# Last-batch tail: direct on-chip normalisation of the final two attention quarters, split output accumulation, and a second PSUM ring for the late score matmuls

A Trainium2 kernel in raw Bass, reviewed for correctness before it was run.

## The reference

~~~python
import numpy as np
import jax
import jax.numpy as jnp
def _softmax(x, axis=-1):
    return jax.nn.softmax(x, axis=axis)
def _gelu(x):
    return jax.nn.gelu(x, approximate=True)
def _silu(x):
    return jax.nn.silu(x)
def _sigmoid(x):
    return jax.nn.sigmoid(x)
def _layernorm(x, axis=-1, eps=1e-05):
    m = jnp.mean(x, axis=axis, keepdims=True)
    v = jnp.var(x, axis=axis, keepdims=True)
    return (x - m) / jnp.sqrt(v + eps)
def _scatter_add(tgt, idx, src, axis=0):
    return tgt.at[idx].add(src)
def _segment_sum(src, seg, n):
    return jax.ops.segment_sum(src, seg, n)
kernel_name = 'mk_prb_d1_jaxref_r4_ac90a2'
def setup_inputs(seed: int=0):
    np.random.seed(seed)
    _w = jnp.asarray
    def _L0_attn_setup():
        import jax, jax.numpy as jnp
        import numpy as np
        EMBED_DIM = 256
        NUM_HEADS = 16
        HEAD_DIM = EMBED_DIM // NUM_HEADS
        B, T = (2, 512)
        key = jax.random.key(seed)
        ks = jax.random.split(key, 7)
        s = 0.02
        return {'x': jax.random.normal(ks[0], (B, T, EMBED_DIM), dtype=jnp.float32), 'Wq': jax.random.normal(ks[1], (EMBED_DIM, EMBED_DIM), dtype=jnp.float32) * s, 'bq': jax.random.normal(ks[2], (EMBED_DIM,), dtype=jnp.float32) * s, 'Wkv': jax.random.normal(ks[3], (2 * HEAD_DIM, EMBED_DIM), dtype=jnp.float32) * s, 'bkv': jax.random.normal(ks[4], (2 * HEAD_DIM,), dtype=jnp.float32) * s, 'Wo': jax.random.normal(ks[5], (EMBED_DIM, EMBED_DIM), dtype=jnp.float32) * s, 'bo': jax.random.normal(ks[6], (EMBED_DIM,), dtype=jnp.float32) * s}
    _L0_attn_in = _L0_attn_setup()
    def _L0_ffn_setup():
        import jax, jax.numpy as jnp
        import numpy as np
        from jax import lax
        TOP_K = 1
        key = jax.random.key(seed)
        ks = jax.random.split(key, 9)
        B, N, C = (4, 512, 256)
        E, L, R = (6, 100, 16)
        return {'feats': jax.random.normal(ks[0], (B, N, C), jnp.float32), 'A': jax.random.normal(ks[1], (E, L, R), jnp.float32) * 0.05, 'B': jax.random.normal(ks[2], (E, R, C), jnp.float32) * 0.05, 'w_gate': jax.random.normal(ks[3], (C, E), jnp.float32) * 0.02, 'wt_w': jax.random.normal(ks[4], (C, C), jnp.float32) * (1.0 / np.sqrt(C)), 'wt_b': jax.random.normal(ks[5], (C,), jnp.float32) * 0.01, 'wd_w': jax.random.normal(ks[6], (C, C), jnp.float32) * (1.0 / np.sqrt(C)), 'wd_b': jax.random.normal(ks[7], (C,), jnp.float32) * 0.01, 'scale': jnp.full((1,), 0.001, jnp.float32)}
    _L0_ffn_in = _L0_ffn_setup()
    _d = {'L0_attn_x': _L0_attn_in['x'], 'L0_attn_Wq': _L0_attn_in['Wq'], 'L0_attn_bq': _L0_attn_in['bq'], 'L0_attn_Wkv': _L0_attn_in['Wkv'], 'L0_attn_bkv': _L0_attn_in['bkv'], 'L0_attn_Wo': _L0_attn_in['Wo'], 'L0_attn_bo': _L0_attn_in['bo'], 'L0_ffn_A': _L0_ffn_in['A'], 'L0_ffn_B': _L0_ffn_in['B'], 'L0_ffn_w_gate': _L0_ffn_in['w_gate'], 'L0_ffn_wt_w': _L0_ffn_in['wt_w'], 'L0_ffn_wt_b': _L0_ffn_in['wt_b'], 'L0_ffn_wd_w': _L0_ffn_in['wd_w'], 'L0_ffn_wd_b': _L0_ffn_in['wd_b'], 'L0_ffn_scale': _L0_ffn_in['scale']}
    _x0 = _d['L0_attn_x']
    _d['L0_attn_x'] = jax.random.normal(jax.random.fold_in(jax.random.key(seed), 1), (16, 512, 256), dtype=_x0.dtype)
    del _x0
    return _d
def reference(L0_attn_x, L0_attn_Wq, L0_attn_bq, L0_attn_Wkv, L0_attn_bkv, L0_attn_Wo, L0_attn_bo, L0_ffn_A, L0_ffn_B, L0_ffn_w_gate, L0_ffn_wt_w, L0_ffn_wt_b, L0_ffn_wd_w, L0_ffn_wd_b, L0_ffn_scale):
    def _L0_attn_ref(x, Wq, bq, Wkv, bkv, Wo, bo):
        import jax, jax.numpy as jnp
        import numpy as np
        EMBED_DIM = 256
        NUM_HEADS = 16
        HEAD_DIM = EMBED_DIM // NUM_HEADS
        B, T = (2, 512)
        bsz, tgt_len, _ = x.shape
        scaling = HEAD_DIM ** (-0.5)
        q = (jnp.einsum('bte,oe->bto', x, Wq) + bq) * scaling
        kv = jnp.einsum('bte,oe->bto', x, Wkv) + bkv
        k, v = (kv[..., :HEAD_DIM], kv[..., HEAD_DIM:])
        qr = q.reshape(bsz, NUM_HEADS * tgt_len, HEAD_DIM)
        attn_weights = jnp.einsum('brd,bsd->brs', qr, k)
        attn_probs = jax.nn.softmax(attn_weights, axis=-1)
        attn_output = jnp.einsum('brs,bsd->brd', attn_probs, v)
        attn_output = attn_output.reshape(bsz, NUM_HEADS, tgt_len, HEAD_DIM)
        attn_output = attn_output.transpose(0, 2, 1, 3).reshape(bsz, tgt_len, EMBED_DIM)
        out = jnp.einsum('bte,oe->bto', attn_output, Wo) + bo
        return out
    def _L0_ffn_ref(feats, A, B, w_gate, wt_w, wt_b, wd_w, wd_b, scale):
        import jax, jax.numpy as jnp
        import numpy as np
        from jax import lax
        TOP_K = 1
        Bsz, N, C = feats.shape
        x = feats.reshape(-1, C)
        n = x.shape[0]
        logits = x @ w_gate
        top_vals, top_idx = lax.top_k(logits, TOP_K)
        top_g = jax.nn.softmax(top_vals, axis=-1)
        gates = jnp.zeros_like(logits).at[jnp.arange(n)[:, None], top_idx].set(top_g)
        tokens = jnp.einsum('elr,erc->elc', A, B)
        attn = jnp.einsum('nc,elc->nel', x, tokens) * C ** (-0.5)
        attn = jax.nn.softmax(attn, axis=-1)
        val = jnp.einsum('elc,dc->eld', tokens, wt_w) + wt_b
        delta_f = jnp.einsum('nel,eld->ned', attn[:, :, 1:], val[:, 1:, :])
        delta = (jnp.einsum('ned,cd->nec', delta_f + x[:, None, :], wd_w) + wd_b) * scale[0]
        combined = jnp.sum(jnp.exp(delta) * gates[:, :, None], axis=1)
        combined = jnp.where(combined == 0, jnp.finfo(jnp.float32).eps, combined)
        out = jnp.log(combined)
        return feats + out.reshape(Bsz, N, C)
    x = L0_attn_x
    xn = _layernorm(x, axis=-1)
    x = x + _L0_attn_ref(xn, L0_attn_Wq, L0_attn_bq, L0_attn_Wkv, L0_attn_bkv, L0_attn_Wo, L0_attn_bo) + _L0_ffn_ref(xn, L0_ffn_A, L0_ffn_B, L0_ffn_w_gate, L0_ffn_wt_w, L0_ffn_wt_b, L0_ffn_wd_w, L0_ffn_wd_b, L0_ffn_scale)
    return x
_drawn_inputs = setup_inputs
def setup_inputs(seed=0):
    import zlib
    import numpy as np
    out = dict(_drawn_inputs(seed))
    spreads = {}
    factors = {'L0_attn_Wq': 8.0,
     'L0_attn_bq': 8.0,
     'L0_attn_Wkv': 8.0,
     'L0_attn_bkv': 8.0,
     'L0_attn_Wo': 8.0,
     'L0_attn_bo': 5.436,
     'L0_ffn_A': 8.0,
     'L0_ffn_B': 8.0,
     'L0_ffn_w_gate': 8.0,
     'L0_ffn_wt_w': 8.0,
     'L0_ffn_wt_b': 8.0,
     'L0_ffn_wd_w': 8.0,
     'L0_ffn_wd_b': 8.0}
    for name, (base, spread) in spreads.items():
        noise = np.random.default_rng([zlib.crc32(name.encode()), seed]).standard_normal(out[name].shape)
        drawn = base * np.exp(spread * noise) if base else spread * noise
        out[name] = jnp.asarray(drawn.astype(out[name].dtype))
    for name, factor in factors.items():
        out[name] = (out[name] * factor).astype(out[name].dtype)
    return out
~~~

## The kernel before

This version passed the check below.

Parts that the change does not touch are left out, as marked.

~~~python
from contextlib import ExitStack
import concourse.bass as bass
from concourse import mybir
F32 = mybir.dt.float32
F16 = mybir.dt.float16
BF16 = mybir.dt.bfloat16
I32 = mybir.dt.int32
ALU = mybir.AluOpType
ACT = mybir.ActivationFunctionType
AX = mybir.AxisListType.X
XY = mybir.AxisListType.XY
NB = 16
T = 512
C = 256
H = 16
D = 16
NE = 6
NL = 100
NR = 16
ER = NE * NR
U0, K0, V0, WC = C, C + ER, C + ER + D, C + ER + D + 32
UKW = ER + D
LN_EPS = 1e-5
F32_EPS = 1.1920928955078125e-07
N1, N2 = 4, 3
PR = 12
LB = 44
LV = 12
NT = 64 * NB
SLOT = {
# ... lines 31 to 39 left out
    "o0": 131, "fo0": 131.6, "o1": 163, "fo1": 163.6, "st0": 165.2, "o2": 179, "fo2": 179.6, "o3": 183,
    "fo3": 183.6, "st1": 185.2,
}
FIRST = {
    "residual": -42, "q10": -52, "qe10": -51.4, "q11": -51, "qe11": -50.4, "qs1": -49.2, "qw1": -46.2,
    "qread": -38, "p": 1.2, "pte": 1.8, "a": 5.2, "mm": 5.8, "d0": 9.2, "dexp0": 9.8,
    "d1": 13.2, "dexp1": 13.8, "guard0": 14.8, "dlog0": 20.2, "radd0": 21.8,
}
LAST = {
    "o0": 125, "fo0": 125.6, "o1": 126, "fo1": 126.6, "st0": 127, "o2": 127.2, "fo2": 127.8, "o3": 128.2,
    "fo3": 128.8, "st1": 129,
}
SETUP = {
    "rng": -88, "rg": -87, "two": -86.5, "bs": -86, "scl": -85.5, "alpha": -60, "bw0": -34, "bwe0": -33.4,
    "bw1": -33.8, "bwe1": -33.3, "w2": -25, "w2e": -24.4,
}
HALF = {"ms": 1.3, "mt": 3.2, "mte": 3.8, "md": 4.4}
QUARTER = {"ot": 63.3, "ow": 64.2}
PARTH = {"lr": 66.2, "or": 66.3, "rec": 68.8, "lw": 69.4, "rb": 72.2, "on": 75.2}
PE_NAMES = ("ab", "pv", "rg", "bs", "bw0", "bw1", "w2", "xt0", "xt1", "uk0", "uk1", "q00", "q01", "q10",
            "q11", "vg", "vt", "mk", "s", "p", "a", "d0", "d1", "d2", "d3", "mt", "o0", "o1", "o2", "o3")
ACT_NAMES = ("root", "alpha", "bwe0", "bwe1", "w2e", "xte0", "xte1", "vge", "vte", "mke", "sexp", "pte", "dexp0",
             "dexp1", "dexp2", "dexp3", "dlog0", "dlog1", "mte", "ex", "ot")
DVE_NAMES = ("rng", "two", "scl", "stats0", "stats1", "stats2", "stats3", "aggr", "var", "refine", "uke0",
             "uke1", "qe00", "qe01", "qe10", "qe11", "gate", "smax", "ssum", "mm", "mx", "rec", "fo0", "fo1", "fo2",
             "fo3")
POOL_NAMES = ("refine", "norm", "residual", "ks", "qs0", "qs1", "mask", "utm", "snorm", "guard0", "guard1", "radd0",
              "radd1", "ms", "on")
SP_NAMES = ("load", "kd", "qw0", "qw1", "qread", "md", "ow", "lr", "or", "lw", "rb", "st0", "st1")
def slots():
    at = {}
    def put(name, slot, key):
        at.setdefault(name, {})[round(100 * slot)] = key
    for b in range(NB):
        special = FIRST if b == 0 else LAST if b == NB - 1 else {}
        for name, slot in SLOT.items():
            put(name, 64 * b + special.get(name, slot), b)
    for name, slot in SETUP.items():
        put(name, slot, 0)
    for n in range(NT + LB):
        put("ab", n - n % 2 + 0.02 * (n % 2), n)
    for n in range(NT):
        put("mx", n + 0.5, n)
        put("ex", n + LB + 0.5, n)
    for v in range(NT // 4):
        put("pv", 4 * (v + LV) + 1, v)
    for g in range(2 * NB):
        for name, slot in HALF.items():
            put(name, 32 * g + 32 + slot, g)
    for g in range(4 * NB):
        for name, slot in QUARTER.items():
            put(name, 16 * g + slot, g)
        if g % 2:
            for name, slot in PARTH.items():
                put(name, 16 * g + slot, g // 2)
    return at
class Engine:
    def __init__(self, e):
        self.e, self.seen = e, {}
    def wait_ge(self, sem, value):
        if value > self.seen.get(id(sem), 0):
            self.seen[id(sem)] = value
            self.e.wait_ge(sem, value)
def build(nc, x, wcat, wqT, woT, wtT, wtb, bq, bkv, bo, wdb, As, Am, scale, out):
    ctx = ExitStack()
    with ctx:
        def sb(name, shape, dt=F32):
            return ctx.enter_context(nc.sbuf_tensor(name, shape, dt))
        def ps(name):
            return ctx.enter_context(nc.psum_tensor(name, [128, 512], F32))
        sems = {}
        def S(name):
            if name not in sems:
                sems[name] = ctx.enter_context(nc.semaphore("s_" + name))
            return sems[name]
        X = sb("X", [128, 2, 4, C])
        XN = sb("XN", [128, 2, 4, C])
# ... lines 117 to 131 left out
        UK = sb("UK", [128, T])
        KS = sb("KS", [128, 2, T], F16)
        K16 = sb("K16", [128, 3, T], F16)
        VGs = sb("VGs", [128, 128])
        VK = sb("VK", [128, 3, 4, 32])
        G = sb("G", [128, 4, NE])
# ... lines 138 to 151 left out
        PT = sb("PT", [128, T])
# ... lines 153 to 155 left out
        P = sb("P", [128, PR, T])
        M = sb("M", [128, 2, 2, H])
        Ms = sb("Ms", [128, 2, H])
        M2 = sb("M2", [128, 2, 2, H], F16)
        MT = sb("MT", [64, 2, 128], F16)
        OTr = sb("OTr", [128, 2, T])
        Lc = sb("Lc", [128, 32])
        Rc = sb("Rc", [128, 32])
        Rb = sb("Rb", [128, T])
        Op = sb("Op", [128, T])
        On = sb("On", [128, 2, 2, T])
        OUT = sb("OUT", [128, 4, C])
        wc = sb("wc", [128, 2, WC])
        wq = sb("wq", [128, 2, C])
        wo = sb("wo", [128, 2, C])
        wt = sb("wt", [128, 2, C])
        BW = sb("BW", [128, 2, ER + 1])
        W2 = sb("W2", [128, C])
        As_s = sb("As_s", [ER, NL])
        Am_s = sb("Am_s", [128, ER + 1])
        bq_s = sb("bq_s", [128, 2])
        bk_s = sb("bk_s", [128, D])
# ... lines 178 to 195 left out
        qd = nc.dram_tensor("q_pieces", (2, 2, H, D, T), F16, kind="Internal").ap()
        od = nc.dram_tensor("o_parts", (2, 2, 8, 2, D, T), F32, kind="Internal").ap()
        ld = nc.dram_tensor("l_parts", (4, 8 * T), F32, kind="Internal").ap()
        def bc(ap, n):
            return ap.unsqueeze(len(ap.shape)).to_broadcast(list(ap.shape) + [n])
        at = slots()
        def due(name, n):
            return at[name].get(n)
        def ticks(*names):
            return sorted({n for name in names for n in at[name]})
        FREED1 = {
            "ab": lambda t: (S("mx"), t + 1), "s": lambda b: (S("sd"), b + 1),
            "uk0": lambda b: (S("uke"), 2 * b + 1), "uk1": lambda b: (S("uke"), 2 * b + 2),
            "q00": lambda b: (S("qe0"), 2 * b + 1), "q01": lambda b: (S("qe0"), 2 * b + 2),
            "q10": lambda b: (S("qe1"), 2 * b + 1), "q11": lambda b: (S("qe1"), 2 * b + 2),
            "a": lambda b: (S("mm"), b + 1), "rg": lambda b: (S("two"), 1), "bs": lambda b: (S("scl"), 1),
            "o0": lambda b: (S("fo"), 4 * b + 1), "o1": lambda b: (S("fo"), 4 * b + 2),
            "o2": lambda b: (S("fo"), 4 * b + 3), "o3": lambda b: (S("fo"), 4 * b + 4),
            "d0": lambda b: (S("cx"), 4 * b + 1), "d1": lambda b: (S("cx"), 4 * b + 2),
            "d2": lambda b: (S("cx"), 4 * b + 3), "d3": lambda b: (S("cx"), 4 * b + 4),
        }
        FREED2 = {
            "ab": lambda t: (S("e"), t - LB + 1), "xt0": lambda b: (S("xte"), 2 * b + 1),
            "xt1": lambda b: (S("xte"), 2 * b + 2), "vg": lambda b: (S("vge"), b + 1),
            "vt": lambda b: (S("gt"), b + 1), "mk": lambda b: (S("mke"), b + 1), "p": lambda b: (S("pte"), b + 1),
            "mt": lambda g: (S("mte"), g + 1), "bw0": lambda b: (S("bwe"), 1), "bw1": lambda b: (S("bwe"), 2),
            "w2": lambda b: (S("w2e"), 1),
        }
        def turns(freed, first, last):
            return sorted((n, name, key) for name in freed for n, key in at[name].items()
                          if name != "ab" or first <= key < last)
        TURNS = (turns(FREED1, 0, NT), turns(FREED2, LB, NT + LB))
        TURN = tuple({(name, key): k for k, (_, name, key) in enumerate(t)} for t in TURNS)
        def bank1(name, key):
            return R1[TURN[0][name, key] % N1]
        def bank2(name, key):
            return R2[TURN[1][name, key] % N2]
        def before1(name, key):
            k = TURN[0][name, key] - N1
            return FREED1[TURNS[0][k][1]](TURNS[0][k][2]) if k >= 0 else (S("id"), 0)
        def before2(name, key):
            k = TURN[1][name, key] - N2
            return FREED2[TURNS[1][k][1]](TURNS[1][k][2]) if k >= 0 else (S("id"), 0)
        block = ctx.enter_context(nc.Block())
        @block.tensor
        def _(e):
            w = Engine(e)
            for n in ticks(*PE_NAMES):
                if (t := due("ab", n)) is not None:
                    u = t - LB
                    if t < NT:
                        b = t // 64
                        if t == 0:
                            w.wait_ge(S("qf"), 96)
                        if t == 16 or t and t % 64 == 0:
                            w.wait_ge(S(f"qr_{b % 2}"), 96 * (b // 2 + 1))
                        if t % 64 == 0:
                            w.wait_ge(S("kd"), 96 * (b + 1))
                        w.wait_ge(*before1("ab", t))
                    if u >= 0:
                        if u % 32 == 0:
                            w.wait_ge(S(f"md_{u // 32 % 2}"), 32 * (u // 64 + 1))
                        w.wait_ge(*before2("ab", t))
                    if t < NT:
                        b, s, h, r = t // 64, t % 64 // 32, t % 32 // 2, 64 * (t % 2)
                        e.matmul(bank1("ab", t)[:, :], Q16[r:r + 48, b % 2, h, 128 * s:128 * s + 128],
                                 K16[r:r + 48, b % 3, :], start=True, stop=True).then_inc(S("a"))
                    if u >= 0:
                        b, g, i, j, r = u // 64, u % 64 // 16, u % 16 // 4, u % 4 // 2, 64 * (1 - u % 2)
                        hh = 2 * g + j
                        e.matmul(bank2("ab", t)[:, :], K16[r:r + 50, b % 3, 128 * i:128 * i + 128],
                                 Q16[r:r + 50, b % 2, :, 32 * hh:32 * hh + 32],
                                 start=True, stop=True).then_inc(S("b"))
                if (v := due("pv", n)) is not None:
                    b, i = v // 16, v % 4
                    w.wait_ge(S("e"), 4 * v + 4)
                    w.wait_ge(S("kv"), b + 1)
                    w.wait_ge(S("ones"), 5)
                    if i == 0:
                        w.wait_ge(S("ot"), v // 4)
                    for j in range(4):
                        p = 4 * v + 2 * (j % 2) + 1 - j // 2
                        mm = e.matmul(pO[32 * j:32 * j + 32, :], VK[:, b % 3, i, :], P[:, p % PR, :],
                                      start=(i == 0), stop=(i == 3))
                    mm.then_inc(S("pv"))
                if due("rg", n) is not None:
                    w.wait_ge(*before1("rg", 0))
                    w.wait_ge(S("id"), 6)
                    w.wait_ge(S("rng"), 1)
                    for k in range(2):
                        mm = e.transpose(bank1("rg", 0)[0:1, 128 * k:128 * k + 128], rng[:, k:k + 1], idf[:, :])
                    mm.then_inc(S("rg"))
                if due("bs", n) is not None:
                    w.wait_ge(*before1("bs", 0))
                    w.wait_ge(S("ones"), 5)
                    w.wait_ge(S("two"), 1)
                    e.matmul(bank1("bs", 0)[:, 0:3], one[:, :], fac[:, 0:3], start=True, stop=True).then_inc(S("bs"))
                for h in range(2):
                    if due(f"bw{h}", n) is not None:
                        w.wait_ge(*before2(f"bw{h}", 0))
                        w.wait_ge(S("wc"), 16)
                        w.wait_ge(S("wt"), 16)
# ... lines 298 to 301 left out
                if due("w2", n) is not None:
                    w.wait_ge(*before2("w2", 0))
                    w.wait_ge(S("bwe"), 2)
                    w.wait_ge(S("wtb"), 16)
                    for c in range(2):
                        mm = e.matmul(bank2("w2", 0)[0:ER + 1, 0:C], BW[:, c, :], wc[:, c, 0:C],
                                      start=(c == 0), stop=(c == 1))
                    mm.then_inc(S("w2"))
                for c in range(2):
                    if (b := due(f"xt{c}", n)) is not None:
# ... lines 312 to 348 left out
                if (b := due("mk", n)) is not None:
                    w.wait_ge(*before2("mk", b))
                    w.wait_ge(S("mk"), b + 1)
                    o = bank2("mk", b)[:, :].bitcast(BF16)
                    for i in range(4):
                        mm = e.transpose(o[0:ER, 128 * i:128 * i + 128], mk[:, i, :], idb[:, :])
                    mm.then_inc(S("mkt"))
                if (b := due("s", n)) is not None:
                    w.wait_ge(*before1("s", b))
                    w.wait_ge(S("utm"), b + 1)
                    w.wait_ge(S("As"), 16)
# ... lines 360 to 363 left out
                if (b := due("p", n)) is not None:
                    w.wait_ge(*before2("p", b))
                    w.wait_ge(S("en"), b + 1)
                    for i in range(4):
                        mm = e.transpose(bank2("p", b)[0:NL, 128 * i:128 * i + 128], En[:, i, :], idf[:, :])
                    mm.then_inc(S("pt"))
                if (b := due("a", n)) is not None:
                    w.wait_ge(*before1("a", b))
                    w.wait_ge(S("pte"), b + 1)
                    w.wait_ge(S("am"), 16)
                    e.matmul(bank1("a", b)[0:ER + 1, :], Am_s[0:NL, :], PT[0:NL, :],
                             start=True, stop=True).then_inc(S("ma"))
                for t in range(4):
                    if (b := due(f"d{t}", n)) is not None:
                        dst = bank1(f"d{t}", b)[:, 0:C]
                        w.wait_ge(*before1(f"d{t}", b))
                        w.wait_ge(S("xte"), 2 * b + 2)
                        w.wait_ge(S("mm"), b + 1)
                        w.wait_ge(S("w2e"), 1)
                        w.wait_ge(S("wdb"), 16)
                        for c in range(2):
                            e.matmul(dst, xT[:, b % 2, c, 128 * t:128 * t + 128], wc[:, c, 0:C],
                                     start=(c == 0), stop=False)
                        e.matmul(dst, MmT[0:ER + 2, 128 * t:128 * t + 128], W2[0:ER + 2, :],
                                 start=False, stop=True).then_inc(S("d"))
                if (g := due("mt", n)) is not None:
                    w.wait_ge(*before2("mt", g))
                    w.wait_ge(S("m2"), g + 1)
                    e.transpose(bank2("mt", g)[:, :].bitcast(F16)[0:64, 0:128],
                                M2[:, :, :, :].rearrange("p a k h -> p (a k h)"), idh[:, :]).then_inc(S("mt"))
                for t in range(4):
                    if (b := due(f"o{t}", n)) is not None:
                        w.wait_ge(*before1(f"o{t}", b))
                        w.wait_ge(S("on"), 2 * b + 2)
                        w.wait_ge(S("wo"), 64)
                        for part in range(2):
                            mm = e.matmul(bank1(f"o{t}", b)[:, 0:C], On[:, b % 2, part, 128 * t:128 * t + 128],
                                          wo[:, part, :], start=(part == 0), stop=(part == 1))
                        mm.then_inc(S("o"))
        @block.scalar
        def _(e):
            w = Engine(e)
            e.preload_act_table_set("natural_log_exp_and_others")
            alpha = e.alloc_register("alpha")
            for n in ticks(*ACT_NAMES):
                if (b := due("root", n)) is not None:
                    w.wait_ge(S("ve"), b + 1)
                    w.wait_ge(S("ry"), b)
                    e.activation(lv[:, :], ve[:, :], ACT.Ln).then_inc(S("lv"))
                    w.wait_ge(S("lv"), b + 1)
                    e.activation(y0[:, :], lv[:, :], ACT.Exp, scale=-0.5).then_inc(S("y0"))
                if due("alpha", n) is not None:
                    w.wait_ge(S("scl"), 1)
                    e.reg_load(alpha, scl[0:1, 2:3].bitcast(I32))
                for h in range(2):
                    if due(f"bwe{h}", n) is not None:
                        w.wait_ge(S("bw"), h + 1)
                        e.copy(BW[:, h, 0:ER], bank2(f"bw{h}", 0)[:, 0:ER]).then_inc(S("bwe"))
                if due("w2e", n) is not None:
                    w.wait_ge(S("w2"), 1)
                    e.copy(W2[0:ER + 1, :], bank2("w2", 0)[0:ER + 1, 0:C]).then_inc(S("w2e"))
                for c in range(2):
                    if (b := due(f"xte{c}", n)) is not None:
                        w.wait_ge(S("xt"), 2 * b + c + 1)
                        w.wait_ge(S("d"), 4 * (b - 1))
                        e.copy(xT[:, b % 2, c, :], bank2(f"xt{c}", b)[:, :]).then_inc(S("xte"))
                if (b := due("vge", n)) is not None:
                    w.wait_ge(S("vg"), b + 1)
                    w.wait_ge(S("vgb"), 64)
                    w.wait_ge(S("vt"), b)
                    e.activation(VGs[:, :], bank2("vg", b)[:, 0:128], ACT.Identity,
                                 bias=vgb[:, 0:1]).then_inc(S("vge"))
                if (b := due("vte", n)) is not None:
                    o = bank2("vt", b)[:, 0:128].rearrange("p (i r) -> p i r", r=32)
                    w.wait_ge(S("vt"), b + 1)
                    w.wait_ge(S("pv"), 16 * (b - 2))
                    w.wait_ge(S("g1"), b)
                    e.copy(VK[:, b % 3, :, 0:D], o[:, :, 0:D]).then_inc(S("kv"))
                    e.copy(G[:, :, :], o[:, :, D:D + NE]).then_inc(S("gt"))
                if (b := due("mke", n)) is not None:
                    w.wait_ge(S("mkt"), b + 1)
                    w.wait_ge(S("mm"), b)
                    w.wait_ge(S("utm"), b)
                    e.copy(mkT[0:ER, :], bank2("mk", b)[0:ER, :].bitcast(BF16)[:, 0:T]).then_inc(S("mke"))
                if (b := due("sexp", n)) is not None:
                    w.wait_ge(S("sd"), b + 1)
                    w.wait_ge(S("en"), b)
                    e.activation(Es[:, :, :], Sd[:, :, :], ACT.Exp, scale=C ** -0.5).then_inc(S("es"))
                if (b := due("pte", n)) is not None:
                    w.wait_ge(S("pt"), b + 1)
                    w.wait_ge(S("ma"), b)
                    e.copy(PT[0:NL, :], bank2("p", b)[0:NL, :]).then_inc(S("pte"))
                for t in range(4):
                    if (b := due(f"dexp{t}", n)) is not None:
                        w.wait_ge(S("d"), 4 * b + t + 1)
                        w.wait_ge(S("scale"), 16)
                        w.wait_ge(S("lg"), 2 * (b - 1) + t // 2 + 1)
                        e.activation(Cx[:, t, :], bank1(f"d{t}", b)[:, 0:C], ACT.Exp,
                                     scale=sc_s[:, 0:1]).then_inc(S("cx"))
                for k in range(2):
                    if (b := due(f"dlog{k}", n)) is not None:
                        w.wait_ge(S("c1"), 2 * b + k + 1)
                        e.activation(Cz[:, 2 * k:2 * k + 2, :], Cx[:, 2 * k:2 * k + 2, :], ACT.Ln).then_inc(S("lg"))
                if (g := due("mte", n)) is not None:
                    w.wait_ge(S("mt"), g + 1)
                    if g >= 2:
                        w.wait_ge(S(f"md_{g % 2}"), 32 * (g // 2))
                    e.copy(MT[:, g % 2, :], bank2("mt", g)[0:64, :].bitcast(F16)[:, 0:128]).then_inc(S("mte"))
                if (u := due("ex", n)) is not None:
                    w.wait_ge(S("b"), u + 1)
                    if u >= PR:
                        w.wait_ge(S("pv"), (u - PR) // 4 + 1)
                    e.activation(P[:, u % PR, :], bank2("ab", u + LB)[:, :], ACT.Exp, scale=alpha).then_inc(S("e"))
                if (g := due("ot", n)) is not None:
                    w.wait_ge(S("pv"), 4 * g + 4)
                    if g >= 2:
                        w.wait_ge(S(f"ow_{g % 2}"), 16 * (g // 2))
                    e.copy(OTr[:, g % 2, :], pO[:, :]).then_inc(S("ot"))
        @block.vector
        def _(e):
            w = Engine(e)
            e.memset(Am_s[:, :], 1.0).then_inc(S("amd"))
# ... lines 486 to 494 left out
            for a in range(2):
                e.memset(K16[64 * a + 32:64 * a + 64, :, :], 2.0 ** 15).then_inc(S("kc"))
            for k in range(NE):
                e.memset(prio[:, k:k + 1], float(NE - k)).then_inc(S("prio"))
            for n in ticks(*DVE_NAMES):
                if due("rng", n) is not None:
                    w.wait_ge(S("wq"), 16)
                    e.tensor_reduce(wmx[:, 0:1], wq[:, :, :], XY, ALU.max,
                                    apply_absolute_value=True).then_inc(S("wm"))
                    w.wait_ge(S("bq"), 16)
                    e.tensor_reduce(bmx[:, 0:1], bq_s[:, :], AX, ALU.max, apply_absolute_value=True).then_inc(S("wm"))
                    w.wait_ge(S("wc"), 16)
                    e.tensor_reduce(wmx[:, 1:2], wc[:, :, K0:K0 + D], XY, ALU.max,
                                    apply_absolute_value=True).then_inc(S("wm"))
                    w.wait_ge(S("bk"), 16)
                    e.tensor_reduce(bmx[:, 1:2], bk_s[:, :], AX, ALU.max, apply_absolute_value=True).then_inc(S("wm"))
                    w.wait_ge(S("wm"), 4)
                    e.scalar_tensor_tensor(out=rng[:, :], in0=wmx[:, :], scalar=float(C), in1=bmx[:, :],
                                           op0=ALU.mult, op1=ALU.max).then_inc(S("rng"))
                if due("two", n) is not None:
                    w.wait_ge(S("rg"), 1)
# ... lines 516 to 579 left out
                if (b := due("gate", n)) is not None:
                    w.wait_ge(S("gt"), b + 1)
                    e.tensor_reduce(gmx[:, :], G[:, :, :], AX, ALU.max).then_inc(S("g0"))
                    w.wait_ge(S("g0"), b + 1)
                    e.tensor_tensor(geq[:, :, :], G[:, :, :], bc(gmx[:, :], NE), ALU.is_equal).then_inc(S("g1"))
                    w.wait_ge(S("g1"), b + 1)
                    w.wait_ge(S("prio"), NE)
                    e.tensor_tensor(gw[:, :, :], geq[:, :, :], prio[:, :].unsqueeze(1).to_broadcast([128, 4, NE]),
                                    ALU.mult).then_inc(S("g2"))
                    w.wait_ge(S("g2"), b + 1)
                    e.tensor_reduce(gm2[:, :], gw[:, :, :], AX, ALU.max).then_inc(S("g3"))
                    w.wait_ge(S("g3"), b + 1)
                    w.wait_ge(S("mk"), b)
                    e.tensor_tensor(oh[:, :, :], gw[:, :, :], bc(gm2[:, :], NE), ALU.is_equal).then_inc(S("oh"))
                if (b := due("smax", n)) is not None:
                    s4 = bank1("s", b)[:, 0:4 * NL].rearrange("p (i l) -> p i l", l=NL)
# ... lines 596 to 598 left out
                    w.wait_ge(S("es"), b)
                    e.tensor_tensor(Sd[:, :, :], s4, bc(smx[:, :], NL), ALU.subtract).then_inc(S("sd"))
                if (b := due("ssum", n)) is not None:
                    w.wait_ge(S("es"), b + 1)
                    e.tensor_reduce(sL[:, :], Es[:, :, :], AX, ALU.add).then_inc(S("sl"))
                    w.wait_ge(S("sl"), b + 1)
                    w.wait_ge(S("en"), b)
                    e.reciprocal(sR[:, :], sL[:, :]).then_inc(S("sr"))
                if (b := due("mm", n)) is not None:
                    w.wait_ge(S("ma"), b + 1)
# ... lines 609 to 611 left out
                    e.tensor_tensor(MmT[0:ER + 1, :], bank1("a", b)[0:ER + 1, :], mkT[0:ER + 1, :],
                                    ALU.mult).then_inc(S("mm"))
                if (t := due("mx", n)) is not None:
                    w.wait_ge(S("a"), t + 1)
                    w.wait_ge(S("m2"), t // 32 - 1)
                    e.tensor_reduce(M[:, t // 32 % 2, t % 2, t % 32 // 2:t % 32 // 2 + 1], bank1("ab", t)[:, :], AX,
                                    ALU.max, negate=True).then_inc(S("mx"))
                if (nh := due("rec", n)) is not None:
                    w.wait_ge(S("lr"), 16 * (nh + 1))
                    w.wait_ge(S("lw"), 16 * nh)
                    e.reciprocal(Rc[:, :], Lc[:, :]).then_inc(S("rec"))
                for t in range(4):
                    if (b := due(f"fo{t}", n)) is not None:
                        w.wait_ge(S("o"), 4 * b + t + 1)
                        w.wait_ge(S("r2"), 2 * b + t // 2 + 1)
                        w.wait_ge(S(f"st_{t // 2}"), 16 * b)
                        e.tensor_tensor(OUT[:, t, :], bank1(f"o{t}", b)[:, 0:C], Rs[:, b % 5, t, :],
                                        ALU.add).then_inc(S("fo"))
        @block.gpsimd
        def _(e):
            w = Engine(e)
            e.memset(idf[:, :], 0.0).then_inc(S("id"))
            e.memset(idb[:, :], 0.0).then_inc(S("id"))
            e.memset(idh[:, :], 0.0).then_inc(S("id"))
            w.wait_ge(S("id"), 3)
            for m in (idf, idh, idb):
                e.affine_select(out=m[:, :], in_=m[:, :], compare_op=ALU.not_equal, fill=1.0, base=0,
                                pattern=[[-1, 128]], channel_multiplier=1).then_inc(S("id"))
            for n in ticks(*POOL_NAMES):
                if (b := due("refine", n)):
                    w.wait_ge(S("y0"), b + 1)
                    e.tensor_tensor(y2[:, :], y0[:, :], y0[:, :], ALU.mult).then_inc(S("y2"))
                    w.wait_ge(S("y2"), b + 1)
                    e.tensor_tensor(y3[:, :], y2[:, :], ve[:, :], ALU.mult).then_inc(S("y3"))
                    w.wait_ge(S("y3"), b + 1)
                    e.tensor_scalar(y4[:, :], y3[:, :], -0.5, 1.5, ALU.mult, ALU.add).then_inc(S("y4"))
                    w.wait_ge(S("y4"), b + 1)
                    e.tensor_tensor(rstd[:, :], y4[:, :], y0[:, :], ALU.mult).then_inc(S("ry"))
                if (b := due("norm", n)) is not None:
                    w.wait_ge(S("mvd"), b + 1)
                    e.tensor_scalar(nmu[:, :], mv[:, :, 0], -1.0, None, ALU.mult).then_inc(S("nm"))
                    w.wait_ge(S("nm"), b + 1)
                    w.wait_ge(S("ry"), b + 1)
                    w.wait_ge(S("xt"), 2 * (b - 1))
                    w.wait_ge(S("r0"), b - 1)
                    for i in range(4):
                        e.tensor_scalar(XN[:, b % 2, i, :], X[:, b % 2, i, :], nmu[:, i:i + 1], rstd[:, i:i + 1],
                                        ALU.add, ALU.mult).then_inc(S("xn"))
                if (b := due("residual", n)) is not None:
                    w.wait_ge(S("xn"), 4 * b + 4)
# ... lines 662 to 704 left out
                for k in range(2):
                    if (b := due(f"guard{k}", n)) is not None:
                        cx, cz = Cx[:, 2 * k:2 * k + 2, :], Cz[:, 2 * k:2 * k + 2, :]
                        w.wait_ge(S("cx"), 4 * b + 2 * k + 2)
                        e.tensor_scalar(cz, cx, 0.0, F32_EPS, ALU.is_equal, ALU.mult).then_inc(S("c0"))
                        w.wait_ge(S("c0"), 2 * b + k + 1)
                        e.tensor_tensor(cx, cx, cz, ALU.add).then_inc(S("c1"))
# ... lines 712 to 716 left out
                if (nh := due("on", n)) is not None:
                    w.wait_ge(S("or"), 16 * (nh + 1))
                    w.wait_ge(S("rb"), 16 * (nh + 1))
                    w.wait_ge(S("o"), 4 * (nh // 2 - 1))
                    e.tensor_tensor(On[:, nh // 2 % 2, nh % 2, :].rearrange("p (t h) -> p h t", h=H),
                                    Op[:, :].rearrange("p (h t) -> p h t", h=H),
                                    Rb[:, :].rearrange("p (h t) -> p h t", h=H), ALU.mult).then_inc(S("on"))
        @block.sync
        def _(e):
# ... lines 726 to 729 left out
            e.dma_start(bq_s[:, :], bq.rearrange("(c p) -> p c", p=128),
                        allow_slow_non_contiguous=True).then_inc(S("bq"), 16)
            e.dma_start(bk_s[:, :], bkv[0:D].partition_broadcast(128)).then_inc(S("bk"), 16)
            w.wait_ge(S("b0"), 2)
            e.dma_start(ukb[96:112, :], bkv[0:D].rearrange("(p a) -> p a", a=1),
                        allow_slow_non_contiguous=True).then_inc(S("ukb"), 16)
            for i in range(4):
                e.dma_start(vgb[32 * i:32 * i + D, :], bkv[D:2 * D].rearrange("(p a) -> p a", a=1),
                            allow_slow_non_contiguous=True).then_inc(S("vgb"), 16)
            e.dma_start(wt[:, :, :], wtT.rearrange("(c p) n -> p c n", p=128)).then_inc(S("wt"), 16)
            e.dma_start(BW[:, :, ER], wtb.rearrange("(c p) -> p c", p=128),
                        allow_slow_non_contiguous=True).then_inc(S("wtb"), 16)
            e.dma_start(bo_s[:, :], bo.partition_broadcast(128)).then_inc(S("bo"), 16)
            e.dma_start(sc_s[:, :], scale.partition_broadcast(128)).then_inc(S("scale"), 16)
            e.dma_start(As_s[:, :], As).then_inc(S("As"), 16)
            e.dma_start(W2[ER + 1:ER + 2, :], wdb.rearrange("(a n) -> a n", a=1)).then_inc(S("wdb"), 16)
            for k in range(4):
                e.dma_start(wo[32 * k:32 * k + 32, :, :],
                            woT.rearrange("(a c w r) n -> a w r c n", a=2, c=2, w=2)[k % 2, k // 2]).then_inc(S("wo"), 16)
            w.wait_ge(S("am0"), 1)
            e.dma_start(Am_s[1:NL, 0:ER], Am[1:NL, :]).then_inc(S("am"), 16)
            for n in ticks(*SP_NAMES):
                if (b := due("load", n)):
                    w.wait_ge(S("xn"), 4 * (b - 1))
                    w.wait_ge(S("r0"), b - 1)
                    e.dma_start(X[:, b % 2, :, :],
                                x[b].rearrange("(i p) c -> p i c", p=128)).then_inc(S(f"x_{b % 2}"), 16)
                if (b := due("kd", n)) is not None:
                    w.wait_ge(S("kl"), b + 1)
                    w.wait_ge(S("kc"), 2)
                    w.wait_ge(S("b"), 64 * (b - 2))
                    for k, piece in enumerate((0, 0, 1)):
                        for a in range(2):
                            p = 64 * a + 16 * k
                            e.dma_start(K16[p:p + 16, b % 3, :], KS[96:112, piece, :]).then_inc(S("kd"), 16)
                for g in range(2):
                    if (b := due(f"qw{g}", n)) is not None:
# ... lines 767 to 790 left out
                if (g := due("ow", n)) is not None:
                    b, part = g // 4, g % 4 // 2
                    w.wait_ge(S("ot"), g + 1)
                    w.wait_ge(S("or"), 16 * (2 * (b - 2) + part + 1))
                    w.wait_ge(S("lr"), 16 * (2 * (b - 2) + part + 1))
                    e.dma_start(od[b % 2, part, 4 * (g % 2):4 * (g % 2) + 4].rearrange("j s r t -> (j s r) t"),
                                OTr[:, g % 2, :]).then_inc(S(f"ow_{g % 2}"), 16)
                if (nh := due("lr", n)) is not None:
                    w.wait_ge(S("ow_0"), 16 * (nh + 1))
# ... lines 800 to 803 left out
                if (nh := due("or", n)) is not None:
                    w.wait_ge(S("on"), nh)
                    e.dma_start(Op[:, :], od[nh // 2 % 2, nh % 2, :, 0]).then_inc(S("or"), 16)
                if (nh := due("lw", n)) is not None:
                    w.wait_ge(S("rec"), nh + 1)
                    w.wait_ge(S("rb"), 16 * (nh - 3))
                    e.dma_start(ld[nh % 4].rearrange("(p n) -> p n", n=32), Rc[:, :]).then_inc(S("lw"), 16)
                if (nh := due("rb", n)) is not None:
                    w.wait_ge(S("lw"), 16 * (nh + 1))
                    w.wait_ge(S("on"), nh)
                    e.dma_start(Rb[:, :], ld[nh % 4].rearrange("(j t) -> j t", t=T).unsqueeze(1)
                                .to_broadcast([8, D, T])).then_inc(S("rb"), 16)
                for k in range(2):
                    if (b := due(f"st{k}", n)) is not None:
                        w.wait_ge(S("fo"), 4 * b + 2 * k + 2)
                        e.dma_start(out[b, 256 * k:256 * k + 256, :].rearrange("(i p) c -> p i c", p=128),
                                    OUT[:, 2 * k:2 * k + 2, :]).then_inc(S(f"st_{k}"), 16)
            for k in range(2):
                w.wait_ge(S(f"st_{k}"), 16 * NB)
                w.wait_ge(S(f"qr_{k}"), 96 * (NB // 2))
                w.wait_ge(S(f"ow_{k}"), 16 * 2 * NB)
def kernel(**inputs):
    import numpy as np
    import concourse.bacc as bacc
    from concourse.bass_utils import run_bass_kernel_spmd
    a = {k: np.asarray(v) for k, v in inputs.items()}
    AA, BB, Wkv = a["L0_ffn_A"], a["L0_ffn_B"], a["L0_attn_Wkv"]
    arrays = {
        "x": a["L0_attn_x"],
        "wcat": np.concatenate([a["L0_ffn_wd_w"].T, BB.reshape(ER, C).T, Wkv.T, a["L0_ffn_w_gate"],
# ... lines 834 to 848 left out
    for name, v in arrays.items():
        v = np.ascontiguousarray(v)
        feed[f"in_{name}"] = v
        args.append(nc.dram_tensor(f"in_{name}", v.shape, mybir.dt.from_np(v.dtype), kind="ExternalInput").ap())
    o = nc.dram_tensor("out_0", (NB, T, C), F32, kind="ExternalOutput").ap()
# ... lines 854 to 857 left out
~~~

## The change

The end of the kernel is shortened by keeping the last two attention quarters (g = 62 and 63) on chip. Their DRAM round trip for denominators and layout is replaced: a selector matmul broadcasts each denominator row over its 32 partitions, VectorE divides, and a zero-padded copy of Wo takes the result in its native layout. The last batch's output projection is accumulated in three steps, so that only the last step waits for the final quarter. Once the max pass is over, the odd score matmuls move to the idle ring R1, and nearby slots are shifted to suit.

~~~diff
--- before.py
+++ after.py
@@ -45,10 +45,16 @@
     "qread": -38, "p": 1.2, "pte": 1.8, "a": 5.2, "mm": 5.8, "d0": 9.2, "dexp0": 9.8,
     "d1": 13.2, "dexp1": 13.8, "guard0": 14.8, "dlog0": 20.2, "radd0": 21.8,
 }
 LAST = {
-    "o0": 125, "fo0": 125.6, "o1": 126, "fo1": 126.6, "st0": 127, "o2": 127.2, "fo2": 127.8, "o3": 128.2,
+    "o0": 108.2, "o1": 108.4, "o2": 108.6, "o3": 108.8, "fo0": 125.6, "fo1": 126.6, "st0": 127, "fo2": 127.8,
     "fo3": 128.8, "st1": 129,
+}
+LAST_BUT_ONE = {"o2": 167, "fo2": 167.6, "o3": 171, "fo3": 171.6, "st1": 172.2}
+TAIL = {
+    "sl0": 102.4, "sl1": 115, "nl00": 101.1, "nl01": 101.2, "nl02": 101.3, "nl03": 101.4, "nl10": 115.5, "nl11": 115.6,
+    "nl12": 115.7, "nl13": 115.8, "oa0": 109.2, "oa1": 109.4, "oa2": 109.6, "oa3": 109.8, "ob0": 125, "ob1": 126,
+    "ob2": 127.2, "ob3": 128.2,
 }
 SETUP = {
     "rng": -88, "rg": -87, "two": -86.5, "bs": -86, "scl": -85.5, "alpha": -60, "bw0": -34, "bwe0": -33.4,
     "bw1": -33.8, "bwe1": -33.3, "w2": -25, "w2e": -24.4,
@@ -56,43 +62,49 @@
 HALF = {"ms": 1.3, "mt": 3.2, "mte": 3.8, "md": 4.4}
 QUARTER = {"ot": 63.3, "ow": 64.2}
 PARTH = {"lr": 66.2, "or": 66.3, "rec": 68.8, "lw": 69.4, "rb": 72.2, "on": 75.2}
 PE_NAMES = ("ab", "pv", "rg", "bs", "bw0", "bw1", "w2", "xt0", "xt1", "uk0", "uk1", "q00", "q01", "q10",
-            "q11", "vg", "vt", "mk", "s", "p", "a", "d0", "d1", "d2", "d3", "mt", "o0", "o1", "o2", "o3")
+            "q11", "vg", "vt", "mk", "s", "p", "a", "d0", "d1", "d2", "d3", "mt", "o0", "o1", "o2", "o3", "sl0", "sl1",
+            "oa0", "oa1", "oa2", "oa3", "ob0", "ob1", "ob2", "ob3")
 ACT_NAMES = ("root", "alpha", "bwe0", "bwe1", "w2e", "xte0", "xte1", "vge", "vte", "mke", "sexp", "pte", "dexp0",
              "dexp1", "dexp2", "dexp3", "dlog0", "dlog1", "mte", "ex", "ot")
 DVE_NAMES = ("rng", "two", "scl", "stats0", "stats1", "stats2", "stats3", "aggr", "var", "refine", "uke0",
              "uke1", "qe00", "qe01", "qe10", "qe11", "gate", "smax", "ssum", "mm", "mx", "rec", "fo0", "fo1", "fo2",
-             "fo3")
+             "fo3", "nl00", "nl01", "nl02", "nl03", "nl10", "nl11", "nl12", "nl13")
 POOL_NAMES = ("refine", "norm", "residual", "ks", "qs0", "qs1", "mask", "utm", "snorm", "guard0", "guard1", "radd0",
               "radd1", "ms", "on")
 SP_NAMES = ("load", "kd", "qw0", "qw1", "qread", "md", "ow", "lr", "or", "lw", "rb", "st0", "st1")
 def slots():
     at = {}
     def put(name, slot, key):
         at.setdefault(name, {})[round(100 * slot)] = key
     for b in range(NB):
-        special = FIRST if b == 0 else LAST if b == NB - 1 else {}
+        special = FIRST if b == 0 else LAST_BUT_ONE if b == NB - 2 else LAST if b == NB - 1 else {}
         for name, slot in SLOT.items():
             put(name, 64 * b + special.get(name, slot), b)
     for name, slot in SETUP.items():
         put(name, slot, 0)
+    for name, slot in TAIL.items():
+        put(name, 64 * (NB - 1) + slot, NB - 1)
     for n in range(NT + LB):
         put("ab", n - n % 2 + 0.02 * (n % 2), n)
+        if n >= NT and n % 2:
+            put("bd", n - n % 2 + 0.02, n)
     for n in range(NT):
         put("mx", n + 0.5, n)
         put("ex", n + LB + 0.5, n)
     for v in range(NT // 4):
-        put("pv", 4 * (v + LV) + 1, v)
+        put("pv", 4 * (v + LV + (v + LV >= NT // 4)) + 1, v)
     for g in range(2 * NB):
         for name, slot in HALF.items():
             put(name, 32 * g + 32 + slot, g)
     for g in range(4 * NB):
         for name, slot in QUARTER.items():
-            put(name, 16 * g + slot, g)
-        if g % 2:
+            if name == "ot" or g < 4 * NB - 2:
+                put(name, 16 * g + slot + 4 * (g >= 4 * NB - 4), g)
+        if g % 2 and g < 4 * NB - 2:
             for name, slot in PARTH.items():
-                put(name, 16 * g + slot, g // 2)
+                put(name, 16 * g + slot + 4 * (g >= 4 * NB - 4), g // 2)
     return at
 class Engine:
     def __init__(self, e):
         self.e, self.seen = e, {}
@@ -164,8 +176,12 @@
         Rb = sb("Rb", [128, T])
         Op = sb("Op", [128, T])
         On = sb("On", [128, 2, 2, T])
         OUT = sb("OUT", [128, 4, C])
+        pick = sb("pick", [128, 4, 32])
+        RL = sb("RL", [128, 2, 4, H, 8])
+        OnL = sb("OnL", [128, 2, T])
+        woL = sb("woL", [128, 2, C])
         wc = sb("wc", [128, 2, WC])
         wq = sb("wq", [128, 2, C])
         wo = sb("wo", [128, 2, C])
         wt = sb("wt", [128, 2, C])
@@ -212,25 +228,30 @@
             "o0": lambda b: (S("fo"), 4 * b + 1), "o1": lambda b: (S("fo"), 4 * b + 2),
             "o2": lambda b: (S("fo"), 4 * b + 3), "o3": lambda b: (S("fo"), 4 * b + 4),
             "d0": lambda b: (S("cx"), 4 * b + 1), "d1": lambda b: (S("cx"), 4 * b + 2),
             "d2": lambda b: (S("cx"), 4 * b + 3), "d3": lambda b: (S("cx"), 4 * b + 4),
+            "bd": lambda t: (S("e"), t - LB + 1), "sl0": lambda b: (S("rl"), 4),
         }
         FREED2 = {
             "ab": lambda t: (S("e"), t - LB + 1), "xt0": lambda b: (S("xte"), 2 * b + 1),
             "xt1": lambda b: (S("xte"), 2 * b + 2), "vg": lambda b: (S("vge"), b + 1),
             "vt": lambda b: (S("gt"), b + 1), "mk": lambda b: (S("mke"), b + 1), "p": lambda b: (S("pte"), b + 1),
             "mt": lambda g: (S("mte"), g + 1), "bw0": lambda b: (S("bwe"), 1), "bw1": lambda b: (S("bwe"), 2),
-            "w2": lambda b: (S("w2e"), 1),
+            "w2": lambda b: (S("w2e"), 1), "sl1": lambda b: (S("rl"), 8),
         }
         def turns(freed, first, last):
             return sorted((n, name, key) for name in freed for n, key in at[name].items()
-                          if name != "ab" or first <= key < last)
+                          if name != "ab" or first <= key < last and key not in at["bd"].values())
         TURNS = (turns(FREED1, 0, NT), turns(FREED2, LB, NT + LB))
         TURN = tuple({(name, key): k for k, (_, name, key) in enumerate(t)} for t in TURNS)
         def bank1(name, key):
             return R1[TURN[0][name, key] % N1]
         def bank2(name, key):
             return R2[TURN[1][name, key] % N2]
+        def bankB(t):
+            return bank1("bd", t) if ("bd", t) in TURN[0] else bank2("ab", t)
+        def beforeB(t):
+            return before1("bd", t) if ("bd", t) in TURN[0] else before2("ab", t)
         def before1(name, key):
             k = TURN[0][name, key] - N1
             return FREED1[TURNS[0][k][1]](TURNS[0][k][2]) if k >= 0 else (S("id"), 0)
         def before2(name, key):
@@ -254,17 +275,17 @@
                         w.wait_ge(*before1("ab", t))
                     if u >= 0:
                         if u % 32 == 0:
                             w.wait_ge(S(f"md_{u // 32 % 2}"), 32 * (u // 64 + 1))
-                        w.wait_ge(*before2("ab", t))
+                        w.wait_ge(*beforeB(t))
                     if t < NT:
                         b, s, h, r = t // 64, t % 64 // 32, t % 32 // 2, 64 * (t % 2)
                         e.matmul(bank1("ab", t)[:, :], Q16[r:r + 48, b % 2, h, 128 * s:128 * s + 128],
                                  K16[r:r + 48, b % 3, :], start=True, stop=True).then_inc(S("a"))
                     if u >= 0:
                         b, g, i, j, r = u // 64, u % 64 // 16, u % 16 // 4, u % 4 // 2, 64 * (1 - u % 2)
                         hh = 2 * g + j
-                        e.matmul(bank2("ab", t)[:, :], K16[r:r + 50, b % 3, 128 * i:128 * i + 128],
+                        e.matmul(bankB(t)[:, :], K16[r:r + 50, b % 3, 128 * i:128 * i + 128],
                                  Q16[r:r + 50, b % 2, :, 32 * hh:32 * hh + 32],
                                  start=True, stop=True).then_inc(S("b"))
                 if (v := due("pv", n)) is not None:
                     b, i = v // 16, v % 4
@@ -392,15 +413,33 @@
                     e.transpose(bank2("mt", g)[:, :].bitcast(F16)[0:64, 0:128],
                                 M2[:, :, :, :].rearrange("p a k h -> p (a k h)"), idh[:, :]).then_inc(S("mt"))
                 for t in range(4):
                     if (b := due(f"o{t}", n)) is not None:
+                        parts = 2 if b < NB - 1 else 1
                         w.wait_ge(*before1(f"o{t}", b))
-                        w.wait_ge(S("on"), 2 * b + 2)
+                        w.wait_ge(S("on"), 2 * b + parts)
                         w.wait_ge(S("wo"), 64)
-                        for part in range(2):
+                        for part in range(parts):
                             mm = e.matmul(bank1(f"o{t}", b)[:, 0:C], On[:, b % 2, part, 128 * t:128 * t + 128],
                                           wo[:, part, :], start=(part == 0), stop=(part == 1))
-                        mm.then_inc(S("o"))
+                        if parts == 2:
+                            mm.then_inc(S("o"))
+                for k in range(2):
+                    if (b := due(f"sl{k}", n)) is not None:
+                        w.wait_ge(*(before1, before2)[k](f"sl{k}", b))
+                        w.wait_ge(S("pk"), 1)
+                        w.wait_ge(S("ot"), 4 * b + 3 + k)
+                        e.matmul((bank1, bank2)[k](f"sl{k}", b)[:, :], pick[:, :, :].rearrange("p j r -> p (j r)"), OTr[:, k, :],
+                                 start=True, stop=True).then_inc(S("lsum"))
+                for k, name in enumerate(("oa", "ob")):
+                    for t in range(4):
+                        if (b := due(f"{name}{t}", n)) is not None:
+                            w.wait_ge(S("woL"), 128)
+                            w.wait_ge(S("nl"), 4 * k + t + 1)
+                            mm = e.matmul(bank1(f"o{t}", b)[:, 0:C], OnL[:, k, 128 * t:128 * t + 128], woL[:, k, :],
+                                          start=False, stop=(k == 1))
+                            if k == 1:
+                                mm.then_inc(S("o"))
         @block.scalar
         def _(e):
             w = Engine(e)
             e.preload_act_table_set("natural_log_exp_and_others")
@@ -472,9 +511,9 @@
                 if (u := due("ex", n)) is not None:
                     w.wait_ge(S("b"), u + 1)
                     if u >= PR:
                         w.wait_ge(S("pv"), (u - PR) // 4 + 1)
-                    e.activation(P[:, u % PR, :], bank2("ab", u + LB)[:, :], ACT.Exp, scale=alpha).then_inc(S("e"))
+                    e.activation(P[:, u % PR, :], bankB(u + LB)[:, :], ACT.Exp, scale=alpha).then_inc(S("e"))
                 if (g := due("ot", n)) is not None:
                     w.wait_ge(S("pv"), 4 * g + 4)
                     if g >= 2:
                         w.wait_ge(S(f"ow_{g % 2}"), 16 * (g // 2))
@@ -619,8 +658,18 @@
                 if (nh := due("rec", n)) is not None:
                     w.wait_ge(S("lr"), 16 * (nh + 1))
                     w.wait_ge(S("lw"), 16 * nh)
                     e.reciprocal(Rc[:, :], Lc[:, :]).then_inc(S("rec"))
+                for k in range(2):
+                    for t in range(4):
+                        if (b := due(f"nl{k}{t}", n)) is not None:
+                            sums = (bank1, bank2)[k](f"sl{k}", b)[:, :].rearrange("p (h t) -> p h t", h=H)[:, :, 8 * t:8 * t + 8]
+                            w.wait_ge(S("lsum"), k + 1)
+                            e.reciprocal(RL[:, k, t, :, :], sums).then_inc(S("rl"))
+                            w.wait_ge(S("rl"), 4 * k + t + 1)
+                            e.tensor_tensor(OnL[:, k, 128 * t:128 * t + 128].rearrange("p (t h) -> p h t", h=H),
+                                            OTr[:, k, :].rearrange("p (h t) -> p h t", h=H)[:, :, 8 * t:8 * t + 8],
+                                            RL[:, k, t, :, :], ALU.mult).then_inc(S("nl"))
                 for t in range(4):
                     if (b := due(f"fo{t}", n)) is not None:
                         w.wait_ge(S("o"), 4 * b + t + 1)
                         w.wait_ge(S("r2"), 2 * b + t // 2 + 1)
@@ -636,8 +685,11 @@
             w.wait_ge(S("id"), 3)
             for m in (idf, idh, idb):
                 e.affine_select(out=m[:, :], in_=m[:, :], compare_op=ALU.not_equal, fill=1.0, base=0,
                                 pattern=[[-1, 128]], channel_multiplier=1).then_inc(S("id"))
+            e.memset(woL[:, :, :], 0.0).then_inc(S("wo0"))
+            w.wait_ge(S("id"), 6)
+            e.tensor_copy(pick[:, :, :], bc(idf[:, :].rearrange("p (j r) -> p j r", r=32)[:, :, D], 32)).then_inc(S("pk"))
             for n in ticks(*POOL_NAMES):
                 if (b := due("refine", n)):
                     w.wait_ge(S("y0"), b + 1)
                     e.tensor_tensor(y2[:, :], y0[:, :], y0[:, :], ALU.mult).then_inc(S("y2"))
@@ -745,8 +797,13 @@
             e.dma_start(W2[ER + 1:ER + 2, :], wdb.rearrange("(a n) -> a n", a=1)).then_inc(S("wdb"), 16)
             for k in range(4):
                 e.dma_start(wo[32 * k:32 * k + 32, :, :],
                             woT.rearrange("(a c w r) n -> a w r c n", a=2, c=2, w=2)[k % 2, k // 2]).then_inc(S("wo"), 16)
+            w.wait_ge(S("wo0"), 1)
+            for k in range(2):
+                for j in range(4):
+                    e.dma_start(woL[32 * j:32 * j + D, k, :], woT.rearrange("(a c w m r) n -> c w a m r n", a=2, c=2, w=2, m=2)
+                                [1, k, j // 2, j % 2]).then_inc(S("woL"), 16)
             w.wait_ge(S("am0"), 1)
             e.dma_start(Am_s[1:NL, 0:ER], Am[1:NL, :]).then_inc(S("am"), 16)
             for n in ticks(*SP_NAMES):
                 if (b := due("load", n)):
@@ -820,9 +877,9 @@
                                     OUT[:, 2 * k:2 * k + 2, :]).then_inc(S(f"st_{k}"), 16)
             for k in range(2):
                 w.wait_ge(S(f"st_{k}"), 16 * NB)
                 w.wait_ge(S(f"qr_{k}"), 96 * (NB // 2))
-                w.wait_ge(S(f"ow_{k}"), 16 * 2 * NB)
+                w.wait_ge(S(f"ow_{k}"), 16 * (2 * NB - 1))
 def kernel(**inputs):
     import numpy as np
     import concourse.bacc as bacc
     from concourse.bass_utils import run_bass_kernel_spmd
~~~

## The check

The check is the build for the chip, then a run in the instruction-level simulator with its race detector on. The run must end, and the outputs must be finite and agree with the reference within bounds. The ways it can end:

A. it passes
B. a data race: two accesses to the same memory (SBUF, PSUM or DRAM) that nothing orders, a PSUM bank conflict among them
C. a semaphore race: a wait that different increments can meet, or an increment or clear that is not ordered with a wait and can change what the wait sees
D. deadlock or hang: instructions wait on each other for ever, whether the build finds the cycle, the simulator stops, or the run times out
E. NaN or inf turns up in an output or on the way
F. wrong values: finite, but they differ from the reference by more than the check allows
G. a read of memory that was never written or still holds another tile's data, or an access out of bounds
H. the build refuses the kernel: no space, an operand or instruction that the hardware rules do not allow, or a check of the builder such as low-precision accumulation
I. the chip stops the program with an error

## The review, before the run

**R1 ring order (highest risk).** With b = 15 based at 960, the R1 turns after the last `ab` run as follows:
- bd1025 and bd1027, then o0 of batch 14 at 1027.
- bd1029 to bd1059, then o1(14) at 1059.
- bd1061, bd1063, sl0 at 1062.4, o2(14) at 1063.
- bd1065, bd1067, o3(14) at 1067, then o0 to o3(15) at 1068.2 to 1068.8.

With four banks each turn waits for the turn four back:
- bd1025 waits for ab1020 (`mx`).
- bd1035 waits for o0(14), freed by fo0 at 1027.6.
- sl0 waits for bd1059 (`e`), and o2(14) waits for o1(14), freed at 1059.6.
- o3(14) waits for sl0, that is `rl` >= 4.
- o0(15) waits for o2(14), o1(15) for bd1065, o2(15) for bd1067, and o3(15) for o3(14).

The last four turns are consecutive, so their banks are distinct. No visible R1 turn follows, so the open accumulations are not disturbed before `ob`. The slots of d0 to d3 are hidden, but FIRST puts d0 and d1 near slot 10, far from 108.

**Cross-engine cycles.** DVE reaches nl00 at 1061.1 and blocks on sl0, which is PE tick 1062.4. Up to that tick PE needs `e` and `ot` among others, and fo1(14), which o2(14) needs right after it, precedes nl00 on DVE. After that, fo2(14) needs o2, and o3(14) needs nl03. No cycle appears. sl1 at 1075 waits for `ot` 64 (ACT 1075.3), which needs pv 255 at PE 1073.

**Shifted pv and ot.** v = 243 stays at 1021 and v = 244 moves to 1029, after ot60 at 1027.3. ex 988 at 1032.5 needs v = 244. The last ex, u = 1023 at 1067.5, needs v = 252 at 1061, which needs ot62 at 1059.3. All are in order.

**R2.** Even keys remain there. mt31 at 1027.2 waits for ab1023, ab1032 waits for mt31, and sl1 waits for ab1062. Sorted turn order agrees with PE program order. A concurrent even/odd pair writes one R2 bank and one R1 bank, so it never shares a bank.

**Counts.**
- `ow` runs for g = 0 to 61, so each parity has 31. The final wait `16 * (2 * NB - 1)` matches.
- ot62 and ot63 wait for 16·31, the writes of g = 60 and 61.
- `on` reaches 31, and the last batch waits for `2 * b + parts` = 31.
- `o` is incremented only at `ob` for b = 15, in t order. `woL` gets 8·16 = 128.
- `rl` and `nl` reach 4k+t+1. `lsum` is 1, then 2.

**OTr.** g = 62 and 63 use different halves, which are not overwritten afterwards. DVE's reads are ordered through `ot`, then the selector matmul, then `lsum`. The `ot` >= 63 wait for sl0 was already issued by pv 252.

**Selector and layout.** `pick` is one at p = 32j+16, so every row of group j receives that group's denominator. VK columns 16 to 31 were already multiplied into pO in the passing version, so NaN there is unlikely. `OnL` uses the same (t h) order as `On`: tokens 8t to 8t+7 give columns 128t to 128t+127.

**woL.** Group j of quarter g holds hh = 8(j//2) + 2g + j%2. With part 1 and k = g%2 the channel is 128(j//2) + 64 + 32k + 16(j%2) + d. This is exactly the index `[1, k, j // 2, j % 2]`. Rows 16 to 31 of each group are zero from the memset. `wo0` orders the memset before the DMAs, and `woL` orders both before PE.

**PSUM accumulation.** o{t} starts the group, oa and ob use `start=False`, and only ob stops. Columns and partitions are identical, so the written bits are set. This is the first-matmul rule on the Trainium skill's page "PSUM — Partial Sum Buffer".

**Build and space.** The new tiles take about 10.5 KiB per partition. Six semaphores are added. The selector matmul is 128×128×512 fp32, one bank. Pool touches no PSUM. `idf` is read after `id` >= 6.

**Numerics.** The denominators are positive, and the division is the same reciprocal and multiply as before.

Least trusted: the R1 ring between 1059 and 1069, where sl0, late bd turns, batch 14 outputs and the held groups share four banks. Worked out, it holds.

A 86%, B 4%, C 1%, D 4%, E 1%, F 2%, G 1%, H 1%, I 0%.

Forecast: A.

## The result

The version passed the check. It also gave the right result on a Trainium2 chip.

## Which parts matter

Each of these was run through the same check:

- the change without its part at lines 623 to 824 (from `for t in range(4):`) of the kernel before: deadlocked ("DeadlockException: Deadlock detected! / simulate(): machine quiescent with 40 timeline(s) still parked — deadlock: /   core 0 I-13199: parked on SemWait { wait: SyncWait { sync_type: semaphore, id: 163, ant_name: Some("s_o"), wait_mode: sem_ge_imm, wait_value: Some(59), wait_reg: None }, receive_overhead_ns: 11 }")

## Why

The version passed the check and was right on a chip. One run with a part left out parked in a way that fits one missing hand-over, although that part holds several. The other reasons below come from counting in the code.

**The selector's ready signal.** On Pool, `e.tensor_copy(pick[:, :, :], ...).then_inc(S("pk"))` comes before the tick loop. On PE the order is o1 of batch 14 at 1059, then sl0 at 960 + 102.4 = 1062.4 with `w.wait_ge(S("pk"), 1)`, then o2 of batch 14 at 896 + 167 = 1063.

The run without the part at lines 623 to 824 has no `pick` copy, so nothing raises `pk`; it also lacks the nl division (`rl`, `nl`) and the woL setup, whose waits come later on PE. Its shown waiter needs `s_o` at 59. The visible match is fo2 of batch 14 on VectorE: 4·14 + 2 + 1 = 59. Fourteen batches give 56 and o0, o1 of batch 14 give 58; o2 stands behind sl0 on PE. So the count fits PE stopped at sl0. The other 39 parked timelines are not printed. The same run also restored the final `ow` wait of 512, which 31 writes per parity (496) could not meet.

**Ring R1.** The last turns are bd1059, o1(14), bd1061, bd1063, sl0, o2(14), bd1065, bd1067, o3(14), then o0 to o3 of batch 15. Each waits for the turn four back. o3(14) therefore waits for `"sl0": lambda b: (S("rl"), 4)`, and nl00 to nl03 (1061.1 to 1061.4) come before fo3(14) (1067.6) on VectorE. With fo3(14) in front of them, VectorE would wait for o3(14), and o3(14) for VectorE (not run).

`LAST_BUT_ONE` matters as much. At 896 + 179 = 1075, o2(14) would come after o0(15) to o3(15) in the ring and wait for o0(15) to be freed. That needs fo0(15), which needs ob0 at 1085, later on the same PE queue. That would be a deadlock (not run).

**Open accumulations.** o{t} of batch 15 starts the sum; oa and ob add with `start=False, stop=(k == 1)`. The four turns are consecutive, hence four banks, and no visible R1 turn follows. The Trainium skill's page "PSUM — Partial Sum Buffer" says a first matmul clears the written bits of its whole bank over the quadrants it writes. On a chip, `start=True` on oa would have lost the part-0 sum and given wrong values (not run). Another ring turn in one of those banks ahead of ob would wait for fo{t} of batch 15 and hang, as above (not run).

**Counts.** `on` reaches 31, and batch 15 waits for `2 * b + parts` = 31; the old `2 * b + 2` would ask for 32 and hang (not run). For batch 15 `o` rises only at ob. `woL` gets 8·16 = 128, `rl` and `nl` reach 8.

**OTr.** g = 62 fills half 0 and g = 63 half 1. Each copy raises `ot`, sl{k} waits for it, and the division waits for `lsum`. Neither half is written again.

**Layout.** `pick` has its ones at partition 32j + 16, so each group's denominator reaches its 32 rows. The index `[1, k, j // 2, j % 2]` gives channel 128(j//2) + 64 + 32k + 16(j%2) + d, matching head 8(j//2) + 2g + j%2 at part 1.

**Not settled.** Rows 17 to 31 of each `OTr` group now enter contractions with zero weights, and zero times NaN is NaN. The passing run, under a check that fails a NaN on the way, shows no harm; the lines that fill those columns of `VK` are left out. No run tests the slot shifts or the bd ring alone, and no timing is shown.

## On a chip

A simulator pass alone would leave open how the engines interleave on silicon; here the stated chip run also gave the right result, which closes that for the run made. The PSUM page of the skill says wrong written-bit use gives wrong numbers and no error, so on a chip only a comparison with the reference, as made here, covers the split accumulation. Nothing shown gives the chip's time or says how often it was run.

## The review in hindsight

The forecast was right. The deciding step was the listing of the last R1 turns with each turn's holder four back, above all "o3(14) waits for sl0, that is `rl` >= 4", together with its walk of VectorE's order, which noted that "o3(14) needs nl03" and found no cycle. The consecutive turns of o0(15) to o3(15) then protected the held sums.

One gap remains. The review never counted `pk`, although sl0 waits for it and the run with the part left out stopped in a way that fits exactly that wait.

It also said of VK columns 16 to 31 that they "were already multiplied into pO in the passing version, so NaN there is unlikely". The change newly contracts over those rows in the selector matmul and in oa and ob, so they must be finite. The step was sound: the check fails a NaN on the way and a read of memory never written, and the version before passed it.

## What to carry to other kernels

When work is inserted into a rotating PSUM ring, list the turns in order, name what frees the turn one ring-length back, and check that this release does not stand behind the waiter, directly or through a chain of waits on other engines. Count every new semaphore, one-shot setup signals included: here the run without the setup and the division parked with a count that fits an in-order engine stopped at an early inserted step, with the previous batch's output stuck behind it. For an accumulation held open across other work, confirm that no other matmul with a start flag takes that bank in between, since it would clear the written bits on the quadrants it writes.
